# A change to a kernel

A Trainium2 kernel in raw Bass. Each change is traced through the code before it is run; then its result is given, and at the end why.

## The kernel

This version passes the check below. Parts that the changes do not touch are left out, as marked.

~~~python
import concourse.bass as bass
from concourse import mybir
from contextlib import ExitStack
P = 128
EPS = 1e-5
DEN_EPS = 1e-6
def build(nc, x, Wq, bq, Wk, bk, Wv, bv, Wo, bo, g1, be1, g2, be2, W1, c1, W2, c2, gf, bef,
          ln_g, ln_b, bn_g, bn_b, bn_mean, bn_var, Wr, br, W_down, b_down, W_up, b_up, out):
    F32 = mybir.dt.float32
    F32R = mybir.dt.float32r
    I32 = mybir.dt.int32
    ALU = mybir.AluOpType
    ACT = mybir.ActivationFunctionType
    AX = mybir.AxisListType
    SEQS, S, D = x.shape
    L = Wq.shape[0]
    F = W1.shape[2]
    FC = F // P
# ... lines 19 to 25 left out
    with ExitStack() as ctx:
# ... lines 27 to 36 left out
        mean_mat = sb("mean_mat", [P, P], F32R)
        ones = sb("ones", [P, P])
        eps_col = sb("eps_col", [P, 1])
# ... lines 40 to 45 left out
        NVEC = 7 * L + FC * L + 6
        R_C1 = 7 * L
        R_FFN = R_C1 + FC * L
        cols = sb("cols", [P, NVEC])
        NLV = 7 + FC
# ... lines 51 to 54 left out
        z_hi = sb("z_hi", [P, SEQS, S], F32R)
# ... lines 56 to 58 left out
        raw_w2 = sb("raw_w2", [P, FC, D])
# ... lines 60 to 76 left out
        w2_sum = sb("w2_sum", [P, FC])
        w2_c = sb("w2_c", [P, FC, D])
        w2_hi = sb("w2_hi", [P, FC, D], F32R)
        w2_lo = sb("w2_lo", [P, FC, D], F32R)
# ... lines 81 to 86 left out
        c1_f = sb("c1_f", [P, FC])
        colb = sb("colb", [P, FC + 2])
        cb2 = sb("cb2", [P, 1])
# ... lines 90 to 103 left out
        sq1 = sb("sq1", [P, S])
        sq1_hi = sb("sq1_hi", [P, S], F32R)
        sq1_lo = sb("sq1_lo", [P, S], F32R)
        sq2 = sb("sq2", [P, S])
        sq2_hi = sb("sq2_hi", [P, S], F32R)
        sq2_lo = sb("sq2_lo", [P, S], F32R)
        lnv1 = sb("lnv1", [P, S])
        lnv2 = sb("lnv2", [P, S])
        rstd1 = sb("rstd1", [P, S])
        rstd2 = sb("rstd2", [P, S])
# ... lines 114 to 116 left out
        z2 = sb("z2", [P, S])
        hid = sb("hid", [P, FC, S])
        hid_hi = sb("hid_hi", [P, FC, S], F32R)
        hid_lo = sb("hid_lo", [P, FC, S], F32R)
# ... lines 121 to 126 left out
        up_ps = [ps(f"up_ps{i}", [P, S]) for i in range(2)]
        down_ps = ps("down_ps", [P, S])
        names = """pool_waited sp_waited x_in vec_in row_in fold_in const_ready
            kv_ps kvblk kvt_sb att_fold ffn_fold wqkv_split cg2_split wo_ready w1_split ffnw_split
            sq1hi_s sq1lo_s sq2hi_s sq2lo_s hid_hi_s hid_lo_s
# ... lines 132 to 136 left out
            den_ps den_sb rden_s qn att_done sq1_s var1 lnv1_s rstd1_s z1_s z1hi_s z1lo_s
            up gelu down sq2_s var2 lnv2_s rstd2_s z2_s z2hi_s state
# ... lines 139 to 151 left out
        ATT_STEPS, FFN_STEPS = 7, 7
        def dve_fold_att_first(dve, l, wait_free):
            a = l * ATT_STEPS
            dve.wait_ge(s["raw_loaded"], l * LOADS + LOADS)
            if wait_free:
                dve.wait_ge(s["attb_ps"], l)
                dve.wait_ge(s["attb_ready"], l * 5)
                dve.wait_ge(s["wqkv_split"], l * 2)
                dve.wait_ge(s["cg2_split"], l * 2)
            nc.vector.tensor_scalar(lv_a[:, :], layer_vecs[:, l, :], 1.0, None, ALU.mult).then_inc(s["att_fold"], 1)
            nc.vector.reduce_sum(wo_sum[:, :], raw_att[:, 3, :], AX.X).then_inc(s["att_fold"], 1)
            dve.wait_ge(s["att_fold"], a + 1)
            nc.vector.tensor_tensor(bo_be2[:, :], lv_a[:, V_BO:V_BO + 1], lv_a[:, V_BE2P:V_BE2P + 1],
                                    ALU.add).then_inc(s["att_fold"], 1)
            dve.wait_ge(s["att_fold"], a + 2)
            nc.vector.tensor_scalar(wo_sum[:, :], wo_sum[:, :], 1.0 / D, None,
                                    ALU.mult).then_inc(s["att_fold"], 1)
            nc.vector.tensor_scalar(be2_bc[:, :], ones[:, :], lv_a[:, V_BE2P:V_BE2P + 1], None,
                                    ALU.mult).then_inc(s["att_fold"], 1)
            nc.vector.tensor_scalar(fold_att[:, :], raw_att[:, 0:3, :], lv_a[:, V_G2P:V_G2P + 1], None,
                                    ALU.mult).then_inc(s["att_fold"], 1)
            nc.vector.tensor_scalar(fold_cg2[:, :], centre[:, :], lv_a[:, V_G2P:V_G2P + 1], None,
                                    ALU.mult).then_inc(s["att_fold"], 1)
        def dve_split_wqkv(dve, l, wait_free):
# ... lines 176 to 179 left out
            nc.vector.tensor_copy(wqkv_hi[:, :], fold_att[:, :]).then_inc(s["wqkv_split"], 1)
            dve.wait_ge(s["wqkv_split"], l * 2 + 1)
            nc.vector.tensor_tensor(wqkv_lo[:, :], fold_att[:, :], wqkv_hi[:, :].bitcast(F32),
                                    ALU.subtract).then_inc(s["wqkv_split"], 1)
        def dve_split_cg2(dve, l, wait_free):
            dve.wait_ge(s["att_fold"], l * ATT_STEPS + 7)
            if wait_free:
                dve.wait_ge(s["att_done"], l * SEQS)
            nc.vector.tensor_copy(cg2_hi[:, :], fold_cg2[:, :]).then_inc(s["cg2_split"], 1)
            dve.wait_ge(s["cg2_split"], l * 2 + 1)
            nc.vector.tensor_tensor(cg2_lo[:, :], fold_cg2[:, :], cg2_hi[:, :].bitcast(F32),
                                    ALU.subtract).then_inc(s["cg2_split"], 1)
        def dve_fold_wo(dve, l, wait_free):
# ... lines 193 to 195 left out
            nc.vector.tensor_scalar(wo_c[:, :], raw_att[:, 3, :], wo_sum[:, :], None,
                                    ALU.subtract).then_inc(s["wo_ready"], 1)
        def dve_fold_att_biases(dve, l, wait_free):
# ... lines 199 to 206 left out
            nc.vector.tensor_scalar(bkv1_bc[:, 0:D], BIAS[:, 0:D], 1.0, None, ALU.add).then_inc(s["attb_ready"], 1)
            nc.vector.tensor_copy(bkv1_bc[:, D:2 * D], BIAS[:, D:2 * D]).then_inc(s["attb_ready"], 1)
            nc.vector.tensor_copy(colb[:, :], COLB[:, 1:3 + FC]).then_inc(s["attb_ready"], 1)
            nc.vector.tensor_scalar(bq_f[:, 0:1], COLB[:, 0:1], lv_a[:, V_BQ:V_BQ + 1], None,
                                    ALU.add).then_inc(s["attb_ready"], 1)
            nc.vector.tensor_scalar(bq_f[:, 1:2], COLB[:, 0:1], lv_a[:, V_BQ:V_BQ + 1], 1.0,
                                    ALU.add, ALU.add).then_inc(s["attb_ready"], 1)
        def dve_fold_ffn_first(dve, l, wait_free):
            f = l * FFN_STEPS
# ... lines 216 to 220 left out
            nc.vector.tensor_scalar(lv_f[:, :], layer_vecs[:, l, :], 1.0, None, ALU.mult).then_inc(s["ffn_fold"], 1)
            nc.vector.reduce_sum(w2_sum[:, :], raw_w2[:, :, :], AX.X).then_inc(s["ffn_fold"], 1)
            dve.wait_ge(s["ffn_fold"], f + 1)
            nc.vector.tensor_tensor(c2_be1[:, :], lv_f[:, V_C2:V_C2 + 1], lv_f[:, V_BE1:V_BE1 + 1],
                                    ALU.add).then_inc(s["ffn_fold"], 1)
            dve.wait_ge(s["ffn_fold"], f + 2)
            nc.vector.tensor_scalar(w2_sum[:, :], w2_sum[:, :], 1.0 / D, None,
                                    ALU.mult).then_inc(s["ffn_fold"], 1)
            nc.vector.tensor_scalar(fold_w1[:, :], raw_w1[:, :], lv_f[:, V_G1:V_G1 + 1], None,
                                    ALU.mult).then_inc(s["ffn_fold"], 1)
            nc.vector.tensor_scalar(fold_cg1[:, :], centre[:, :], lv_f[:, V_G1:V_G1 + 1], None,
                                    ALU.mult).then_inc(s["ffn_fold"], 1)
            dve.wait_ge(s["ffn_fold"], f + 4)
            nc.vector.tensor_tensor(w2_c[:, :, :], raw_w2[:, :, :],
                                    w2_sum[:, :].unsqueeze(2).to_broadcast([P, FC, D]),
                                    ALU.subtract).then_inc(s["ffn_fold"], 1)
        def dve_split_w1(dve, l, wait_free):
            dve.wait_ge(s["ffn_fold"], l * FFN_STEPS + 5)
            if wait_free:
                dve.wait_ge(s["up"], l * SEQS * FC)
            nc.vector.tensor_copy(w1_hi[:, :], fold_w1[:, :]).then_inc(s["w1_split"], 1)
            dve.wait_ge(s["w1_split"], l * 2 + 1)
            nc.vector.tensor_tensor(w1_lo[:, :], fold_w1[:, :], w1_hi[:, :].bitcast(F32),
                                    ALU.subtract).then_inc(s["w1_split"], 1)
        def dve_split_ffn(dve, l, wait_free):
            dve.wait_ge(s["ffn_fold"], l * FFN_STEPS + 7)
# ... lines 247 to 251 left out
            nc.vector.tensor_tensor(cg1_lo[:, :], fold_cg1[:, :], cg1_hi[:, :].bitcast(F32),
                                    ALU.subtract).then_inc(s["ffnw_split"], 1)
            dve.wait_ge(s["ffnw_split"], l * 4 + 2)
            nc.vector.tensor_tensor(w2_lo[:, :, :], w2_c[:, :, :], w2_hi[:, :, :].bitcast(F32),
                                    ALU.subtract).then_inc(s["ffnw_split"], 1)
        def dve_fold_c1(dve, l, wait_free):
            dve.wait_ge(s["attb_ready"], l * 5 + 5)
            if wait_free:
                dve.wait_ge(s["gelu"], l * SEQS * FC)
            nc.vector.tensor_tensor(c1_f[:, :], colb[:, 1:1 + FC], lv_f[:, V_C1:V_C1 + FC],
                                    ALU.add).then_inc(s["c1_ready"], 1)
        def dve_fold_cb2(dve, l, wait_free):
            if wait_free:
                dve.wait_ge(s["sq2_s"], l * SEQS)
                dve.wait_ge(s["z2_s"], l * SEQS)
            nc.vector.tensor_copy(cb2[:, :], colb[:, 1 + FC:2 + FC]).then_inc(s["cb2_ready"], 1)
        def pe_fold_biases(pe, l, wait_free):
# ... lines 269 to 276 left out
            pe.wait_ge(s["ffn_fold"], l * FFN_STEPS + 3)
            for j in range(FC):
                nc.tensor.matmul(COLB[:, 2 + j:3 + j], raw_w1[:, j * P:(j + 1) * P], lv_f[:, V_BE1:V_BE1 + 1],
                                 start=True, stop=True)
            nc.tensor.matmul(COLB[:, 2 + FC:3 + FC], centre[:, :], c2_be1[:, :],
# ... lines 282 to 309 left out
        with nc.Block() as block:
            @block.sync
            def _(sp):
# ... lines 313 to 316 left out
                sp.dma_start(vec_rows[R_C1:R_C1 + FC * L, :],
# ... lines 318 to 336 left out
            def _(pool):
# ... lines 338 to 341 left out
                nc.gpsimd.memset(eps_col[:, :], EPS).then_inc(c, 1)
# ... lines 343 to 354 left out
                nc.gpsimd.tensor_tensor(centre[:, :], ident[:, :], mean_f32[:, :], ALU.subtract).then_inc(c, 1)
                nc.gpsimd.memset(kv1[:, :, 2 * D:2 * D + 1], 1.0).then_inc(c, 1)
                nc.gpsimd.tensor_copy(mean_mat[:, :], mean_f32[:, :]).then_inc(c, 1)
            @block.scalar
            def _(act):
                act.wait_ge(s["const_ready"], 13)
                act.wait_ge(s["stats"], SEQS * TT)
                nc.scalar.activation(std_x[:, :], mv[:, :, 1], ACT.Sqrt, bias=eps_col[:, :]).then_inc(s["rstd_x"], 1)
                act.wait_ge(s["stats"], SEQS * TT + 2)
                nc.scalar.activation(t_x[:, :], t_x[:, :], ACT.Sqrt, bias=eps_col[:, :]).then_inc(s["rstd_x"], 1)
                act.wait_ge(s["cols_ready"], 1)
                nc.scalar.activation(bn_v[:, 0:1], cols[:, R_FFN + 5:R_FFN + 6], ACT.Sqrt, bias=eps_col[:, :]).then_inc(s["rstd_x"], 1)
                for b in range(SEQS):
                    act.wait_ge(s["zin_ps"], b + 1)
                    nc.scalar.activation(z_hi[:, b, :], kv_ps[b % 2][:, :, :], ACT.Identity).then_inc(s["zin_hi"], 1)
                    act.wait_ge(s["zff_ps"], b + 1)
                    nc.scalar.activation(zf_fm[:, b, :], up_ps[b % 2][:, :], ACT.Identity,
                                         scale=cols[:, R_FFN:R_FFN + 1], bias=cols[:, R_FFN + 1:R_FFN + 2],
                                         accum_out=zf_sum[:, b:b + 1]).then_inc(s["zff"], 1)
                act.wait_ge(s["logit"], 3)
                nc.scalar.activation(lg_e[:, :], lg[:, :], ACT.Exp, bias=r_cols[:, 0:1],
                                     accum_out=r_cols[:, 1:2]).then_inc(s["softmax_e"], 1)
                act.wait_ge(s["gate_bc_r"], 1)
                for b in range(SEQS):
                    act.wait_ge(s["eh_ps"], b + 1)
                    act.wait_ge(e_in[b % 2], 64 * (b // 2 + 1))
                    nc.scalar.activation(e_hid[:, b % 2, :], q_ps[0:HID, :] if b % 2 else att_ps[0:HID, :], ACT.Relu,
                                         bias=eb_down[:, b % 2:b % 2 + 1]).then_inc(s["eh"], 1)
                    act.wait_ge(s["ey"], b + 1)
                    nc.scalar.activation(gate_tm[:, b, :, :], e_y[:, b % 2, :], ACT.Silu,
                                         scale=gate_bc[:, b:b + 1]).then_inc(s["gated"], 1)
            @block.tensor
            def _(pe):
# ... lines 388 to 390 left out
                for b in range(SEQS):
                    pe.wait_ge(s["xn"], 8 * b + 8)
                    if b >= 2:
                        pe.wait_ge(s["state"], b - 1)
# ... lines 395 to 400 left out
                    for t in range(TT):
                        last = nc.tensor.transpose(up_ps[b % 2][:, t * P:(t + 1) * P],
# ... lines 403 to 406 left out
                nc.tensor.matmul(down_ps[0:SEQS, 0:E], z_bn[:, :], wr_sb[:, :], start=True, stop=True).then_inc(s["logit_ps"], 1)
# ... lines 408 to 410 left out
                nc.tensor.matmul(down_ps[:, 0:SEQS], ones[0:SEQS, :], gate_d[:, :], start=True, stop=True).then_inc(s["gate_ps"], 1)
                pe.wait_ge(s["gate_bc_r"], 1)
                for b in range(SEQS):
# ... lines 414 to 419 left out
                    for t in range(TT):
                        last = nc.tensor.matmul(up_ps[b % 2][:, t * P:(t + 1) * P], e_hid[:, b % 2, t * P:(t + 1) * P],
# ... lines 422 to 424 left out
            def _(dve):
# ... lines 426 to 436 left out
                nc.vector.tensor_tensor(t_x[:, :], r_x[:, :], r_x[:, :], ALU.mult).then_inc(s["fstd"], 1)
                dve.wait_ge(s["fstd"], 1)
                nc.vector.tensor_tensor(t_x[:, :], t_x[:, :], mv[:, :, 1], ALU.mult).then_inc(s["stats"], 1)
# ... lines 440 to 442 left out
                nc.vector.tensor_tensor(r_f[:, :], t_x[:, :], r_x[:, :], ALU.mult).then_inc(s["fstd"], 1)
# ... lines 444 to 453 left out
                nc.vector.tensor_copy(layer_vecs[:, 0:L, V_C1:V_C1 + FC],
                                      cols[:, R_C1:R_C1 + FC * L].rearrange("p (l j) -> p l j", l=L)).then_inc(s["lv_ready"], 1)
# ... lines 456 to 465 left out
                for b in range(SEQS):
                    if b >= 2:
                        dve.wait_ge(s["zff_ps"], b - 1)
                    for t in range(TT):
                        i = b * TT + t
                        nc.vector.tensor_scalar(xn_tm[:, b % 2, t * D:(t + 1) * D], x_tm[:, b, t, :], mv[:, i, 0:1],
                                                r_x[:, i:i + 1], ALU.subtract, ALU.mult).then_inc(s["xn"], 1)
                        nc.vector.tensor_scalar(zf_tm[:, b % 2, t * D:(t + 1) * D], x_tm[:, b, t, :], mv[:, i, 0:1],
                                                r_f[:, i:i + 1], ALU.subtract, ALU.mult).then_inc(s["xn"], 1)
                    if b >= 1:
                        c = b - 1
                        dve.wait_ge(s["zin_hi"], c + 1)
                        nc.vector.tensor_tensor(z_lo[:, c, :], kv_ps[c % 2][:, :, :], z_hi[:, c, :].bitcast(F32),
                                                ALU.subtract).then_inc(s["state"], 1)
                c = SEQS - 1
                dve.wait_ge(s["zin_hi"], c + 1)
                nc.vector.tensor_tensor(z_lo[:, c, :], kv_ps[c % 2][:, :, :], z_hi[:, c, :].bitcast(F32),
                                        ALU.subtract).then_inc(s["state"], 1)
# ... lines 484 to 488 left out
                nc.vector.tensor_scalar(z_bn[:, :], zf_sum[:, :], 1.0 / S, None, ALU.mult).then_inc(ch, 1)
                dve.wait_ge(ch, 2)
                nc.vector.tensor_scalar(z_bn[:, :], z_bn[:, :], cols[:, R_FFN + 4:R_FFN + 5], bn_v[:, 1:2],
                                        ALU.subtract, ALU.mult).then_inc(ch, 1)
                dve.wait_ge(ch, 3)
                nc.vector.tensor_scalar(z_bn[:, :], z_bn[:, :], cols[:, R_FFN + 2:R_FFN + 3],
                                        cols[:, R_FFN + 3:R_FFN + 4], ALU.mult, ALU.add).then_inc(ch, 1)
                lgs = s["logit"]
                dve.wait_ge(s["logit_ps"], 1)
                nc.vector.tensor_tensor(lg[:, :], down_ps[0:SEQS, 0:E], br_bc[:, :], ALU.add).then_inc(lgs, 1)
                dve.wait_ge(lgs, 1)
                nc.vector.reduce_max(r_cols[:, 2:3], lg[:, :], AX.X).then_inc(lgs, 1)
                dve.wait_ge(lgs, 2)
                nc.vector.tensor_scalar(r_cols[:, 0:1], r_cols[:, 2:3], -1.0, None, ALU.mult).then_inc(lgs, 1)
                dve.wait_ge(s["softmax_e"], 1)
                nc.vector.reciprocal(r_cols[:, 3:4], r_cols[:, 1:2]).then_inc(lgs, 1)
                dve.wait_ge(lgs, 4)
                nc.vector.tensor_scalar(lg_e[:, :], lg_e[:, :], r_cols[:, 3:4], None, ALU.mult).then_inc(lgs, 1)
                dve.wait_ge(lgs, 5)
                pm = s["pmax_r"]
                nc.vector.reduce_max(r_cols[:, 4:5], lg_e[:, :], AX.X).then_inc(pm, 1)
                dve.wait_ge(pm, 1)
                nc.vector.tensor_scalar(gate_d[:, :], ident[0:SEQS, 0:SEQS], r_cols[:, 4:5], None, ALU.mult).then_inc(pm, 2)
                nc.vector.tensor_scalar(lg[:, :], lg_e[:, :], r_cols[:, 4:5], None, ALU.is_equal).then_inc(lgs, 1)
                dve.wait_ge(lgs, 6)
                nc.vector.tensor_tensor(lg[:, :], lg[:, :], expert_m8[:, :], ALU.mult).then_inc(lgs, 1)
                dve.wait_ge(lgs, 7)
                nc.vector.tensor_reduce(r_cols[:, 5:6], lg[:, :], AX.X, ALU.min).then_inc(lgs, 1)
                dve.wait_ge(lgs, 8)
                nc.vector.tensor_scalar(expert_i[:, :], r_cols[:, 5:6], float(E), None, ALU.add).then_inc(s["routed"], 1)
                dve_fold_att_biases(dve, 0, False)
                dve.wait_ge(s["attb_ready"], 5)
                nc.vector.tensor_copy(cb1[:, :], colb[:, 0:1]).then_inc(s["cb1_ready"], 1)
                dve_fold_c1(dve, 0, False)
                dve_fold_cb2(dve, 0, False)
                dve.wait_ge(s["gate_ps"], 1)
                nc.vector.tensor_copy(gate_bc[:, :], down_ps[:, 0:SEQS]).then_inc(s["gate_bc_r"], 1)
                for b in range(SEQS):
                    dve.wait_ge(s["ey_ps"], b + 1)
                    dve.wait_ge(e_in[b % 2], 64 * (b // 2 + 1))
                    if b >= 2:
                        dve.wait_ge(s["gated"], b - 1)
                    nc.vector.tensor_tensor(e_y[:, b % 2, :].rearrange("p (t d) -> p t d", d=D),
                                            up_ps[b % 2][:, :].rearrange("p (t d) -> p t d", d=D),
                                            eb_up[:, b % 2, :].unsqueeze(1).to_broadcast([P, TT, D]),
                                            ALU.add).then_inc(s["ey"], 1)
        def three_pass(dst, w_hi, w_lo, a_hi, a_lo, start, stop):
            nc.tensor.matmul(dst, w_hi, a_hi, start=start, stop=False)
            nc.tensor.matmul(dst, w_lo, a_hi, start=False, stop=False)
            return nc.tensor.matmul(dst, w_hi, a_lo, start=False, stop=stop)
        def is_unit(u):
            return not isinstance(u, int) or 0 <= u < UNITS
        def after_first(u):
            return not isinstance(u, int) or u > 0
        def is_layer(l):
            return not isinstance(l, int) or l < L
        def pe_kv(pe, u, b):
            pe.wait_ge(s["state"], u + 1)
            if after_first(u):
                pe.wait_ge(s["kv_biased"], u * 2)
            for t in range(TT):
                a_hi, a_lo = z_hi[:, b, t * P:(t + 1) * P], z_lo[:, b, t * P:(t + 1) * P]
                dst = kv_ps[t // 2][:, t % 2, :]
                nc.tensor.matmul(dst, a_hi, wqkv_hi[:, D:3 * D], start=True, stop=False)
                nc.tensor.matmul(dst, a_hi, wqkv_lo[:, D:3 * D], start=False, stop=False)
                last = nc.tensor.matmul(dst, a_lo, wqkv_hi[:, D:3 * D], start=False, stop=True)
                if t % 2:
                    last.then_inc(s["kvproj"], 1)
        def pe_q(pe, u, b):
            if after_first(u):
                pe.wait_ge(s["qphi"], u)
            three_pass(q_ps[:, :], wqkv_hi[:, 0:D], wqkv_lo[:, 0:D], z_hi[:, b, :], z_lo[:, b, :],
                       True, True).then_inc(s["qproj"], 1)
        def pe_kv_ksum(pe, u):
            pe.wait_ge(s["kphi"], u + 1)
            if after_first(u):
                pe.wait_ge(s["kvo_sb"], u)
            for t in range(TT):
                last = nc.tensor.matmul(KV_KSUM, k_phi[:, t, :], kv1[:, t, D:2 * D + 1], start=(t == 0), stop=(t == TT - 1))
            last.then_inc(s["kv_ps"], 1)
        def pe_kv_transpose(pe, u):
            pe.wait_ge(s["kvblk"], u + 1)
            nc.tensor.transpose(KVT, kv_blk[:, :], ident[:, :]).then_inc(s["kvt_ps"], 1)
        def pe_kvo_den(pe, u):
# ... lines 573 to 580 stand in the diff
                pe.wait_ge(s["z1_s"], u)
            three_pass(att_ps[:, :], cg2_hi[:, :], cg2_lo[:, :], z_hi[:, b, :], z_lo[:, b, :], True, False)
# ... lines 583 to 607 stand in the diff
                three_pass(up_ps[j % 2][:, :], w1_hi[:, j * P:(j + 1) * P], w1_lo[:, j * P:(j + 1) * P],
                           z1_hi[:, b % 2, :], z1_lo[:, b % 2, :], True, True).then_inc(s["up"], 1)
        def pe_down(pe, u, b):
            if after_first(u):
                pe.wait_ge(s["z2_s"], u)
            three_pass(down_ps[:, :], cg1_hi[:, :], cg1_lo[:, :], z1_hi[:, b % 2, :], z1_lo[:, b % 2, :], True, False)
            for j in range(FC):
                pe.wait_ge(s["hid_lo_s"], u * FC + j + 1)
                last = three_pass(down_ps[:, :], w2_hi[:, j, :], w2_lo[:, j, :], hid_hi[:, j, :], hid_lo[:, j, :],
                                  False, j == FC - 1)
            last.then_inc(s["down"], 1)
        def pe_period(pe, l, b):
            p = l * SEQS + b
            att, ffn, ln1, ln2, proj = is_unit(p), is_unit(p - 2), is_unit(p - 1), is_unit(p - 3), is_unit(p + 1)
            if ffn:
                if b == 2:
                    pe.wait_ge(s["w1_split"], l * 2 + 2)
                pe_up(pe, p - 2, b)
            if att:
                if b == SEQS - 1:
# ... lines 628 to 639 stand in the diff
                pe_kv(pe, p + 1, (b + 1) % SEQS)
            if att:
                if b == 0:
                    pe.wait_ge(s["wo_ready"], l + 1)
                pe_kvo_den(pe, p)
            if proj:
                pe_q(pe, p + 1, (b + 1) % SEQS)
            if ffn:
                if b == 2:
                    pe.wait_ge(s["ffnw_split"], l * 4 + 4)
                pe_down(pe, p - 2, b)
            if att:
                if b == 0:
                    pe.wait_ge(s["cg2_split"], l * 2 + 2)
                pe_att(pe, p, b)
            if b == SEQS - 2 and is_layer(l + 1):
                pe_fold_biases(pe, l + 1, True)
        def act_period(act, l, b):
            p = l * SEQS + b
            att, ffn, ln1, ln2, proj = is_unit(p), is_unit(p - 2), is_unit(p - 1), is_unit(p - 3), is_unit(p + 1)
            u, v = p - 2, p - 3
            if ffn:
                if b == 2:
                    act.wait_ge(s["c1_ready"], l + 1)
                for j in range(FC):
                    act.wait_ge(s["up"], u * FC + j + 1)
                    if after_first(u):
                        act.wait_ge(s["hid_lo_s"], (u - 1) * FC + j + 1)
# ... lines 668 to 689 stand in the diff
                act.wait_ge(s["den_sb"], p + 1)
                if after_first(p):
                    act.wait_ge(s["qn"], p)
                nc.scalar.activation(rden[:, :], den[:, :], ACT.Exp, scale=-1.0).then_inc(s["rden_s"], 1)
            if proj:
                act.wait_ge(s["kmin"], p + 2)
                if after_first(p + 1):
                    act.wait_ge(s["kphi"], p + 1)
                nc.scalar.activation(k_exp[:, :, :], k_min[:, :, :], ACT.Exp, bias=neg1_col[:, :]).then_inc(s["kexp"], 1)
                act.wait_ge(s["qmin"], p + 2)
                if after_first(p + 1):
                    act.wait_ge(s["qphi"], p + 1)
                nc.scalar.activation(q_exp[:, :], q_min[:, :], ACT.Exp).then_inc(s["qexp"], 1)
            nc.scalar.preload_act_table_set("gelu_and_others")
            if ffn:
                act.wait_ge(s["down"], u + 1)
                if b == 2:
                    act.wait_ge(s["cb2_ready"], l + 1)
                if after_first(u):
                    act.wait_ge(s["sq2lo_s"], u)
                nc.scalar.activation(sq2[:, :], down_ps[:, :], ACT.Square, bias=cb2[:, :]).then_inc(s["sq2_s"], 1)
            if att:
                act.wait_ge(s["att_done"], p + 1)
                if b == 0:
                    act.wait_ge(s["cb1_ready"], l + 1)
                if after_first(p):
                    act.wait_ge(s["sq1lo_s"], p)
                nc.scalar.activation(sq1[:, :], att_ps[:, :], ACT.Square, bias=cb1[:, :]).then_inc(s["sq1_s"], 1)
        def dve_kv_bias(dve, u):
            if after_first(u):
                dve.wait_ge(s["kv_ps"], u)
            for i in range(2):
                dve.wait_ge(s["kvproj"], u * 2 + i + 1)
# ... lines 723 to 728 stand in the diff
            nc.vector.tensor_scalar(k_min[:, :, :], kv1[:, :, 0:D], 1.0, None, ALU.min).then_inc(s["kmin"], 1)
        def dve_q_min(dve, u):
            dve.wait_ge(s["qproj"], u + 1)
# ... lines 732 to 742 stand in the diff
            if after_first(u):
                dve.wait_ge(s["qn"], u)
            nc.vector.scalar_tensor_tensor(q_phi[:, :], q_ps[:, :], bq_f[:, 1:2], q_exp[:, :],
                                           ALU.add, ALU.max).then_inc(s["qphi"], 1)
        def dve_blocks(dve, u):
            dve.wait_ge(s["kv_ps"], u + 1)
            if after_first(u):
                dve.wait_ge(s["den_ps"], u)
            nc.vector.tensor_scalar(ksum_blk[:, :], head_mask[:, :], KV_KSUM[:, D:D + 1], None, ALU.mult).then_inc(s["ksumblk"], 1)
            nc.vector.tensor_tensor(kv_blk[:, :], KV_KSUM[:, 0:D], head_mask[:, :], ALU.mult).then_inc(s["kvblk"], 1)
        def dve_kvt(dve, u):
            dve.wait_ge(s["kvt_ps"], u + 1)
            if after_first(u):
                dve.wait_ge(s["kvo_ps"], u)
            nc.vector.tensor_copy(kvT_blk[:, :], KVT).then_inc(s["kvt_sb"], 1)
        def dve_kvo(dve, u):
            dve.wait_ge(s["kvo_ps"], u + 1)
            if after_first(u):
                dve.wait_ge(s["att_done"], u)
            nc.vector.tensor_copy(kvo[:, :], KVO).then_inc(s["kvo_sb"], 1)
        def dve_period(dve, l, b):
            p = l * SEQS + b
            att, ffn, ln1, ln2, proj = is_unit(p), is_unit(p - 2), is_unit(p - 1), is_unit(p - 3), is_unit(p + 1)
            u, v = p - 2, p - 3
            fold = is_layer(l + 1)
            folded = not isinstance(l, int) or 0 < l < L
            if ln1:
                dve.wait_ge(s["sq1_s"], p)
# ... lines 771 to 776 stand in the diff
                dve_split_ffn(dve, l, True)
            if ffn:
                if after_first(u):
                    dve.wait_ge(s["down"], u)
                for j in range(FC):
                    dve.wait_ge(s["gelu"], u * FC + j + 1)
                    nc.vector.tensor_copy(hid_hi[:, j, :], hid[:, j, :]).then_inc(s["hid_hi_s"], 1)
            if att:
                dve_blocks(dve, p)
# ... lines 786 to 822 stand in the diff
            if b == SEQS - 3 and fold:
                dve_fold_att_first(dve, l + 1, True)
                dve_fold_ffn_first(dve, l + 1, True)
            if b == SEQS - 2 and fold:
                dve_split_wqkv(dve, l + 1, True)
            if b == SEQS - 1 and fold and att:
                dve_fold_wo(dve, l + 1, True)
            if ffn:
                dve.wait_ge(s["sq2_s"], u + 1)
                if after_first(u):
                    dve.wait_ge(s["var2"], u)
                nc.vector.tensor_copy(sq2_hi[:, :], sq2[:, :]).then_inc(s["sq2hi_s"], 1)
            if b == SEQS - 2 and fold:
                dve_fold_att_biases(dve, l + 1, True)
        def pool_period(pool, l, b):
# ... lines 838 to 849 stand in the diff
                for j in range(FC):
                    pool.wait_ge(s["hid_hi_s"], u * FC + j + 1)
                    nc.gpsimd.tensor_tensor(hid_lo[:, j, :], hid[:, j, :], hid_hi[:, j, :].bitcast(F32),
                                            ALU.subtract).then_inc(s["hid_lo_s"], 1)
            if ln1:
                pool.wait_ge(s["z1hi_s"], p)
                nc.gpsimd.tensor_tensor(z1_lo[:, (b - 1) % 2, :], z1[:, :], z1_hi[:, (b - 1) % 2, :].bitcast(F32),
                                        ALU.subtract).then_inc(s["z1lo_s"], 1)
            if ln2:
                pool.wait_ge(s["z2hi_s"], v + 1)
                nc.gpsimd.tensor_tensor(z_lo[:, (b - 3) % SEQS, :], z2[:, :], z_hi[:, (b - 3) % SEQS, :].bitcast(F32),
                                        ALU.subtract).then_inc(s["state"], 1)
            if ffn:
                pool.wait_ge(s["sq2hi_s"], u + 1)
                if after_first(u):
                    pool.wait_ge(s["var2"], u)
                nc.gpsimd.tensor_tensor(sq2_lo[:, :], sq2[:, :], sq2_hi[:, :].bitcast(F32),
                                        ALU.subtract).then_inc(s["sq2lo_s"], 1)
        with nc.Block() as block:
            def all_periods(eng, period):
                period(eng, -1, SEQS - 1)
                for b in range(SEQS):
                    period(eng, 0, b)
                with eng.Fori(1, L - 1) as l:
                    for b in range(SEQS):
                        period(eng, l, b)
                for b in range(SEQS + 3):
                    period(eng, L - 1 + b // SEQS, b % SEQS)
# ... lines 878 to 887 stand in the diff
                    sp.sem_inc(s["sp_waited"], 1)
                    load_layer(sp, l)
            @block.gpsimd
            def _(pool):
                all_periods(pool, pool_period)
            @block.tensor
            def _(pe):
                all_periods(pe, pe_period)
            @block.scalar
            def _(act):
                all_periods(act, act_period)
            @block.vector
            def _(dve):
                all_periods(dve, dve_period)
        h_tm = hid[:, :, :].rearrange("p b (t d) -> p b t d", d=D)
        y_tm = sb("y_tm", [P, 2, TT, D])
        f_st = sb("f_st", [P, SEQS * TT, 6])
        f_mv = sb("f_mv", [P, SEQS * TT, 2])
        f_std = sb("f_std", [P, SEQS * TT])
        f_r = sb("f_r", [P, SEQS * TT])
        g_hi, g_lo = cg2_hi, cg2_lo
        o_sent = [sem(f"o_sent{i}") for i in range(2)]
        with nc.Block() as block:
            @block.gpsimd
            def _(pool):
                f = s["fin"]
                nc.gpsimd.tensor_scalar(fold_cg2[:, :], ident[:, :], layer_vecs[:, L, V_G2P:V_G2P + 1], None,
                                        ALU.mult).then_inc(f, 1)
                nc.gpsimd.tensor_scalar(be2_bc[:, :], ones[:, :], layer_vecs[:, L, V_BE2P:V_BE2P + 1], None,
                                        ALU.mult).then_inc(f, 1)
                pool.wait_ge(f, 2)
                nc.gpsimd.tensor_copy(g_hi[:, :], fold_cg2[:, :]).then_inc(f, 1)
                pool.wait_ge(f, 3)
                nc.gpsimd.tensor_tensor(g_lo[:, :], fold_cg2[:, :], g_hi[:, :].bitcast(F32), ALU.subtract).then_inc(f, 1)
            @block.tensor
            def _(pe):
                pe.wait_ge(s["fin"], 4)
                nc.tensor.matmul(small_ps[:, 0:P], be2_bc[:, :], ident[:, :], start=True, stop=True).then_inc(s["bias_in"], 1)
                banks = [up_ps[0], up_ps[1]]
                for b in range(SEQS):
                    if b >= 2:
                        pe.wait_ge(s["htm"], b - 1)
                    for t in range(TT):
                        a_hi, a_lo = z_hi[:, b, t * P:(t + 1) * P], z_lo[:, b, t * P:(t + 1) * P]
                        dst = banks[b % 2][:, t * P:(t + 1) * P]
                        nc.tensor.matmul(dst, a_hi, g_hi[:, :], start=True, stop=False)
                        nc.tensor.matmul(dst, a_hi, g_lo[:, :], start=False, stop=False)
                        last = nc.tensor.matmul(dst, a_lo, g_hi[:, :], start=False, stop=True)
                    last.then_inc(s["htm_ps"], 1)
            @block.scalar
            def _(act):
                for b in range(SEQS):
                    act.wait_ge(s["fstd"], 3 + TT * (b + 1))
                    nc.scalar.activation(f_std[:, b * TT:(b + 1) * TT], f_mv[:, b * TT:(b + 1) * TT, 1], ACT.Sqrt,
                                         bias=eps_col[:, :]).then_inc(s["frstd"], 1)
            @block.vector
            def _(dve):
                dve.wait_ge(s["bias_in"], 1)
                nc.vector.tensor_copy(bkv1_bc[:, 0:P], small_ps[:, 0:P]).then_inc(s["zsum"], 1)
                dve.wait_ge(s["zsum"], 1)
                sc = s["eh"]
                sent = 0
                for b in range(SEQS + 1):
                    if b < SEQS:
                        dve.wait_ge(s["htm_ps"], b + 1)
                        nc.vector.tensor_tensor(h_tm[:, b % 4], up_ps[b % 2][:, :].rearrange("p (t d) -> p t d", d=D),
                                                bkv1_bc[:, 0:P].unsqueeze(1).to_broadcast([P, TT, D]),
                                                ALU.add).then_inc(s["htm"], 1)
                        dve.wait_ge(s["htm"], b + 1)
                        for t in range(TT):
                            nc.vector.bn_stats(f_st[:, b * TT + t, :], h_tm[:, b % 4, t, :]).then_inc(s["fstat"], 1)
                        for t in range(TT):
                            dve.wait_ge(s["fstat"], SEQS * TT + b * TT + t + 1)
                            nc.vector.bn_aggr(f_mv[:, b * TT + t, :], f_st[:, b * TT + t, :]).then_inc(s["fstd"], 1)
                    if b >= 1:
# ... lines 963 to 970 left out
                        for t in range(TT):
                            i = c * TT + t
                            nc.vector.tensor_scalar(y[:, t, :], h_tm[:, c % 4, t, :], f_mv[:, i, 0:1], f_r[:, i:i + 1],
                                                    ALU.subtract, ALU.mult).then_inc(s["z1hi_s"], 1)
                        dve.wait_ge(s["z1hi_s"], UNITS + TT * (c + 1))
                        nc.vector.tensor_tensor(y, y, gf_bc[:, :].unsqueeze(1).to_broadcast([P, TT, D]), ALU.mult).then_inc(s["z2hi_s"], 1)
                        dve.wait_ge(s["z2hi_s"], UNITS + 3 * c + 1)
                        nc.vector.tensor_tensor(y, y, bef_bc[:, :].unsqueeze(1).to_broadcast([P, TT, D]), ALU.add).then_inc(s["z2hi_s"], 1)
                        dve.wait_ge(s["z2hi_s"], UNITS + 3 * c + 2)
                        nc.vector.tensor_tensor(y, y, gate_tm[:, c], ALU.mult).then_inc(s["z2hi_s"], 1)
                        dve.wait_ge(s["z2hi_s"], UNITS + 3 * c + 3)
                        nc.vector.tensor_tensor(y, y, x_tm[:, c], ALU.add).then_inc(s["out_sent"], 1)
# ... lines 983 to 1007 left out
~~~

## The check

Each version is built for the chip and then run in the instruction-level simulator with its race detector on. The run must end, and the outputs must be finite and agree with the reference within bounds. A version can fail by a data race, a semaphore race, a deadlock, NaN or inf, wrong values, a read of memory that it has not written, or a refusal by the build. The simulator fills memory that was never written with NaN and refuses most reads of bytes that still belong to an earlier tile.

## Change 1, to the kernel above

~~~diff
--- before.py
+++ after.py
@@ -573,8 +573,8 @@
             pe.wait_ge(s["kvt_sb"], u + 1)
             nc.tensor.matmul(KVO, kvT_blk[:, :], wo_c[:, :], start=True, stop=True).then_inc(s["kvo_ps"], 1)
             pe.wait_ge(s["qphi"], u + 1)
-            if is_unit(u - 3):
-                pe.wait_ge(s["lnv2_s"], u - 2)
+            if is_unit(u - 1):
+                pe.wait_ge(s["lnv1_s"], u)
             nc.tensor.matmul(up_ps[1][:, :], ksum_blk[:, :], q_phi[:, :], start=True, stop=True).then_inc(s["den_ps"], 1)
         def pe_att(pe, u, b):
             if after_first(u):
@@ -583,25 +583,24 @@
             pe.wait_ge(s["kvo_sb"], u + 1)
             pe.wait_ge(s["qn"], u + 1)
             nc.tensor.matmul(att_ps[:, :], kvo[:, :], q_n[:, :], start=False, stop=True).then_inc(s["att_done"], 1)
+        def pe_var2(pe, u):
+            if is_unit(u + 1):
+                pe.wait_ge(s["gelu"], (u + 2) * FC - 1)
+            pe.wait_ge(s["sq2lo_s"], u + 1)
+            nc.tensor.matmul(up_ps[0][:, :], mean_mat[:, :], sq2_hi[:, :], start=True, stop=False)
+            nc.tensor.matmul(up_ps[0][:, :], mean_mat[:, :], sq2_lo[:, :], start=False, stop=True).then_inc(s["var2"], 1)
         def pe_var1(pe, u):
             if is_unit(u - 1):
-                pe.wait_ge(s["gelu"], u * FC - 1)
-            pe.wait_ge(s["sq1hi_s"], u + 1)
-            nc.tensor.matmul(up_ps[0][:, :], mean_mat[:, :], sq1_hi[:, :], start=True, stop=False)
+                pe.wait_ge(s["gelu"], u * FC)
             pe.wait_ge(s["sq1lo_s"], u + 1)
-            nc.tensor.matmul(up_ps[0][:, :], mean_mat[:, :], sq1_lo[:, :], start=False, stop=True).then_inc(s["var1"], 1)
-        def pe_var2(pe, u):
-            if is_unit(u + 1):
-                pe.wait_ge(s["gelu"], (u + 2) * FC)
-            pe.wait_ge(s["sq2hi_s"], u + 1)
-            nc.tensor.matmul(up_ps[1][:, :], mean_mat[:, :], sq2_hi[:, :], start=True, stop=False)
-            pe.wait_ge(s["sq2lo_s"], u + 1)
-            nc.tensor.matmul(up_ps[1][:, :], mean_mat[:, :], sq2_lo[:, :], start=False, stop=True).then_inc(s["var2"], 1)
+            nc.tensor.matmul(up_ps[1][:, :], mean_mat[:, :], sq1_hi[:, :], start=True, stop=False)
+            nc.tensor.matmul(up_ps[1][:, :], mean_mat[:, :], sq1_lo[:, :], start=False, stop=True).then_inc(s["var1"], 1)
         def pe_up(pe, u, b):
             pe.wait_ge(s["z1lo_s"], u + 1)
             if is_unit(u + 1):
                 pe.wait_ge(s["den_sb"], u + 2)
-            pe.wait_ge(s["lnv1_s"], u + 1)
+            if is_unit(u - 2):
+                pe.wait_ge(s["lnv2_s"], u - 1)
             for j in range(FC):
                 if j >= 2:
                     pe.wait_ge(s["gelu"], u * FC + j - 1)
@@ -628,12 +627,12 @@
                     if is_layer(l + 1):
                         pe.wait_ge(s["attb_ready"], l * 5 + 10)
                 pe_kv_ksum(pe, p)
+            if ln2:
+                pe_var2(pe, p - 3)
+            if att:
+                pe_kv_transpose(pe, p)
             if ln1:
                 pe_var1(pe, p - 1)
-            if att:
-                pe_kv_transpose(pe, p)
-            if ln2:
-                pe_var2(pe, p - 3)
             if proj:
                 if b == SEQS - 1:
                     pe.wait_ge(s["wqkv_split"], l * 2 + 4)
@@ -668,22 +667,22 @@
                     nc.scalar.activation(hid[:, j, :], up_ps[j % 2][:, :], ACT.Gelu,
                                          bias=c1_f[:, j:j + 1]).then_inc(s["gelu"], 1)
             nc.scalar.preload_act_table_set("natural_log_exp_and_others")
+            if ln2:
+                act.wait_ge(s["var2"], v + 1)
+                nc.scalar.activation(lnv2[:, :], up_ps[0][:, :], ACT.Ln, bias=eps_col[:, :]).then_inc(s["lnv2_s"], 1)
             if ln1:
                 act.wait_ge(s["var1"], p)
-                nc.scalar.activation(lnv1[:, :], up_ps[0][:, :], ACT.Ln, bias=eps_col[:, :]).then_inc(s["lnv1_s"], 1)
+                nc.scalar.activation(lnv1[:, :], up_ps[1][:, :], ACT.Ln, bias=eps_col[:, :]).then_inc(s["lnv1_s"], 1)
             if ln2:
-                act.wait_ge(s["var2"], v + 1)
-                nc.scalar.activation(lnv2[:, :], up_ps[1][:, :], ACT.Ln, bias=eps_col[:, :]).then_inc(s["lnv2_s"], 1)
+                act.wait_ge(s["lnv2_s"], v + 1)
+                if after_first(v):
+                    act.wait_ge(s["z2_s"], v)
+                nc.scalar.activation(rstd2[:, :], lnv2[:, :], ACT.Exp, scale=-0.5).then_inc(s["rstd2_s"], 1)
             if ln1:
                 act.wait_ge(s["lnv1_s"], p)
                 if after_first(p - 1):
                     act.wait_ge(s["z1_s"], p - 1)
                 nc.scalar.activation(rstd1[:, :], lnv1[:, :], ACT.Exp, scale=-0.5).then_inc(s["rstd1_s"], 1)
-            if ln2:
-                act.wait_ge(s["lnv2_s"], v + 1)
-                if after_first(v):
-                    act.wait_ge(s["z2_s"], v)
-                nc.scalar.activation(rstd2[:, :], lnv2[:, :], ACT.Exp, scale=-0.5).then_inc(s["rstd2_s"], 1)
             if att:
                 act.wait_ge(s["den_ps"], p + 1)
                 nc.scalar.activation(den[:, :], up_ps[1][:, :], ACT.Ln, bias=den_eps_col[:, :]).then_inc(s["den_sb"], 1)
@@ -723,6 +722,7 @@
                 nc.vector.tensor_tensor(kv1[:, 2 * i:2 * i + 2, 0:2 * D], kv_ps[i][:, :, :],
                                         bkv1_bc[:, :].unsqueeze(1).to_broadcast([P, 2, 2 * D]),
                                         ALU.add).then_inc(s["kv_biased"], 1)
+        def dve_k_min(dve, u):
             if after_first(u):
                 dve.wait_ge(s["kexp"], u)
             dve.wait_ge(s["kv_biased"], u * 2 + 2)
@@ -732,11 +732,14 @@
             if after_first(u):
                 dve.wait_ge(s["qexp"], u)
             nc.vector.tensor_scalar(q_min[:, :], q_ps[:, :], bq_f[:, 0:1], 0.0, ALU.add, ALU.min).then_inc(s["qmin"], 1)
-        def dve_phi(dve, u):
+        def dve_k_phi(dve, u, between=None):
             dve.wait_ge(s["kexp"], u + 1)
             nc.vector.tensor_scalar(k_exp[:, :, :], k_exp[:, :, :], -1.0, 1.0, ALU.add, ALU.add).then_inc(s["kexpm1"], 1)
+            if between:
+                between()
             dve.wait_ge(s["kexpm1"], u + 1)
             nc.vector.tensor_tensor(k_phi[:, :, :], k_exp[:, :, :], kv1[:, :, 0:D], ALU.max).then_inc(s["kphi"], 1)
+        def dve_q_phi(dve, u):
             dve.wait_ge(s["qexp"], u + 1)
             nc.vector.tensor_scalar(q_exp[:, :], q_exp[:, :], -1.0, 1.0, ALU.add, ALU.add).then_inc(s["qexpm1"], 1)
             dve.wait_ge(s["qexpm1"], u + 1)
@@ -771,6 +774,9 @@
                 if after_first(p - 1):
                     dve.wait_ge(s["var1"], p - 1)
                 nc.vector.tensor_copy(sq1_hi[:, :], sq1[:, :]).then_inc(s["sq1hi_s"], 1)
+                dve.wait_ge(s["sq1hi_s"], p)
+                nc.vector.tensor_tensor(sq1_lo[:, :], sq1[:, :], sq1_hi[:, :].bitcast(F32),
+                                        ALU.subtract).then_inc(s["sq1lo_s"], 1)
             if b == 0 and folded:
                 dve_split_cg2(dve, l, True)
             if b == 2 and folded:
@@ -786,37 +792,44 @@
                 dve_kvt(dve, p)
             if proj:
                 dve_kv_bias(dve, p + 1)
+            if ln2:
+                dve.wait_ge(s["rstd2_s"], v + 1)
+                if after_first(v):
+                    dve.wait_ge(s["state"], v + SEQS)
+                nc.vector.scalar_tensor_tensor(z2[:, :], down_ps[:, :], cb2[:, :], rstd2[:, :],
+                                               ALU.add, ALU.mult).then_inc(s["z2_s"], 1)
+            if proj:
+                dve_k_min(dve, p + 1)
             if ln1:
                 dve.wait_ge(s["rstd1_s"], p)
                 if after_first(p - 1):
                     dve.wait_ge(s["z1lo_s"], p - 1)
                 nc.vector.scalar_tensor_tensor(z1[:, :], att_ps[:, :], cb1[:, :], rstd1[:, :],
                                                ALU.add, ALU.mult).then_inc(s["z1_s"], 1)
+            if ln2:
+                dve.wait_ge(s["z2_s"], v + 1)
+                nc.vector.tensor_copy(z_hi[:, (b - 3) % SEQS, :], z2[:, :]).then_inc(s["z2hi_s"], 1)
+            if proj:
+                dve_q_min(dve, p + 1)
+            if ln1:
                 dve.wait_ge(s["z1_s"], p)
                 if is_unit(p - 3):
                     dve.wait_ge(s["down"], p - 2)
                 nc.vector.tensor_copy(z1_hi[:, (b - 1) % 2, :], z1[:, :]).then_inc(s["z1hi_s"], 1)
             if att and b == 0 and folded:
                 nc.vector.tensor_copy(cb1[:, :], colb[:, 0:1]).then_inc(s["cb1_ready"], 1)
-            if att:
-                dve_kvo(dve, p)
-            if ln2:
-                dve.wait_ge(s["rstd2_s"], v + 1)
-                if after_first(v):
-                    dve.wait_ge(s["state"], v + SEQS)
-                nc.vector.scalar_tensor_tensor(z2[:, :], down_ps[:, :], cb2[:, :], rstd2[:, :],
-                                               ALU.add, ALU.mult).then_inc(s["z2_s"], 1)
-                dve.wait_ge(s["z2_s"], v + 1)
-                nc.vector.tensor_copy(z_hi[:, (b - 3) % SEQS, :], z2[:, :]).then_inc(s["z2hi_s"], 1)
             if b == 2 and folded:
                 dve_fold_cb2(dve, l, True)
-            if proj:
-                dve_q_min(dve, p + 1)
             if att:
                 dve.wait_ge(s["rden_s"], p + 1)
+                if after_first(p):
+                    dve.wait_ge(s["att_done"], p)
                 nc.vector.tensor_tensor(q_n[:, :], q_phi[:, :], rden[:, :], ALU.mult).then_inc(s["qn"], 1)
             if proj:
-                dve_phi(dve, p + 1)
+                dve_k_phi(dve, p + 1, (lambda: dve_kvo(dve, p)) if att else None)
+                dve_q_phi(dve, p + 1)
+            elif att:
+                dve_kvo(dve, p)
             if b == 1 and folded:
                 dve_fold_c1(dve, l, True)
                 dve_split_w1(dve, l, True)
@@ -838,12 +851,6 @@
             p = l * SEQS + b
             ffn, ln1, ln2 = is_unit(p - 2), is_unit(p - 1), is_unit(p - 3)
             u, v = p - 2, p - 3
-            if ln1:
-                pool.wait_ge(s["sq1hi_s"], p)
-                if after_first(p - 1):
-                    pool.wait_ge(s["var1"], p - 1)
-                nc.gpsimd.tensor_tensor(sq1_lo[:, :], sq1[:, :], sq1_hi[:, :].bitcast(F32),
-                                        ALU.subtract).then_inc(s["sq1lo_s"], 1)
             if ffn:
                 if after_first(u):
                     pool.wait_ge(s["down"], u)
@@ -878,10 +885,11 @@
             @block.sync
             def _(sp):
                 with sp.Fori(1, L) as l:
+                    splits, steps = l * 2, l * FFN_STEPS
+                    sp.wait_ge(s["wqkv_split"], splits)
                     sp.wait_ge(s["wo_ready"], l)
-                    sp.wait_ge(s["wqkv_split"], l * 2)
                     sp.sem_inc(s["sp_waited"], 1)
-                    sp.wait_ge(s["ffn_fold"], l * FFN_STEPS)
+                    sp.wait_ge(s["ffn_fold"], steps)
                     sp.wait_ge(s["attb_ps"], l)
                     sp.sem_inc(s["sp_waited"], 1)
                     sp.wait_ge(s["ffnb_ps"], l)
~~~

### Trace

**1. Hunks.**
- `pe_kvo_den`: the guard before the den matmul into `up_ps[1]` becomes `lnv1_s >= u`.
- `pe_var2`: now uses `up_ps[0]`, with gelu threshold `(u+2)*FC-1`. `pe_var1`: now uses `up_ps[1]`, with gelu threshold `u*FC`. Both wait only for the lo half.
- `pe_up`: its `lnv1_s` wait becomes `lnv2_s >= u-1`.
- `pe_period`: the order is var2, transpose, var1.
- ACT: `lnv2` reads bank 0 and comes first, `lnv1` reads bank 1; the two rstd Exps swap.
- DVE helpers: `dve_k_min` and `dve_k_phi`/`dve_q_phi` are split out, with `between`.
- DVE period: `sq1_lo` arrives from Pool; z2, k_min, z1, z_hi, q_min, z1_hi and kvo move; `q_n` gains `att_done >= p`.
- Pool loses `sq1_lo`. SP hoists two expressions and swaps two waits.

**2. Bank 0 (`up_ps[0]`), period p.** Writers are the even j of up(p-2), then var2(p-3). The last even gelu is j=FC-2, count (p-2)*FC+FC-1 = (p-1)*FC-1. var2 with u=p-3 waits `(u+2)*FC-1`, the same number. This needs even FC; FC is not printed as a number, but `h_tm[:, b % 4]` on `hid` suggests 4. At p=3 and FC=4 it waits for 7, and unit 1's j=2 gelu makes 7. Next, up(p-1) in period p+1 waits `lnv2_s >= u-1` = p-2, which is lnv2(p-3). That closes the reuse.

**3. Bank 0 at the edges.** At p=3, up(1) has no lnv2 wait (u-2=-1). The previous occupant is up(0), read through gelu 3. PE passed var1(1) in period 2 with `gelu >= 4`, so it is ordered. At p=UNITS+2, var2(UNITS-1) has no gelu wait. The previous occupant is var2(UNITS-2), read by lnv2. down(UNITS-1) waited `z2_s >= UNITS-1`; z2(UNITS-2) waited on rstd2, which waited on lnv2. Ordered by semaphores.

**4. Bank 1 (`up_ps[1]`).** Occupants are the odd j of up(p-2), var1(p-1), den(p). var1 with u=p-1 waits gelu (p-1)*FC, exactly the last gelu of unit p-2. den(p) waits `lnv1_s >= p`, which is lnv1(p-1). up(p-1) in the next period waits `den_sb >= u+2` = p+1, which is den(p). At p=1 var1(0) follows den(0) without a gelu wait. It does wait `sq1lo_s >= 1`, reached through sq1(0), `att_done`, `qn`, `rden_s`, `den_sb`. At p=UNITS+1 up(UNITS-1) has no den wait. The last occupant is var1(UNITS-1), and `z1lo_s >= UNITS` descends from z1, rstd1 and lnv1. Ordered.

**5. Dropped hi waits.** Does `sq2lo_s >= u+1` prove `sq2_hi`? Pool waits `sq2hi_s >= u+1` before it. For sq1, DVE waits `sq1hi_s >= p` before `sq1_lo`. Both closed.

**6. `sq1_lo` on DVE.** The removed Pool block held `sq1hi_s >= p` and `var1 >= p-1`. The first is restated; the second stands above the `sq1_hi` copy on the same queue, so the old matmul reads are complete. ACT's overwrite of `sq1` waits `sq1lo_s >= p`, which covers both DVE reads. The form (F32 in, `bitcast(F32)` in, F32R out) matches `w1_lo`, already on VectorE. `sq1lo_s` in the printed lines now has DVE as its only incrementer.

**7. ACT buffers.** `lnv2(v)` overwrites what rstd2(v-1) read. var2(v) follows sq2(v), then down(v), which waited `z2_s >= v`, and z2(v-1) needed rstd2(v-1). `lnv1` has the same chain through att(p-1)'s `z1_s >= p-1`. The rstd outputs keep their z-waits.

**8. z2 and z1.** z2 moved up: it waits `rstd2_s >= v+1` and `state >= v+SEQS`, the latter meaning Pool's z_lo(v-1) is done. Its source, down_ps(p-3), survives because down(p-2) waits `z2_s >= p-2`. The `z_hi` copy waits `z2_s >= v+1`. Its slot (b-3)%SEQS is not the slot of kv/q(p+1) or att(p), and unit p-3's readers finished before its own var2. z1_hi keeps `z1_s >= p` and `down >= p-2`. The cb1 copy follows that z1 wait. cb2 at b=2 waits `z2_s >= l*SEQS`, and z2 of unit l*SEQS-1 is issued earlier in that period.

**9. kvo after q_n.** Does q_n now overwrite what att(p-1) reads? The new `att_done >= p` closes it. kvo keeps its own `att_done` and `kvo_ps` waits. `k_phi` still waits `kexpm1` after `between()`. q_phi waits `qn >= p+1`, and qn(p) followed the den matmul. KVO's next risk is kv_ksum(p+1), which waits `kvo_sb >= p+1`; pe_fold_biases sits after pe_att, which waits `kvo_sb >= p+1`. The placement of KVO and BIAS is left out.

**10. k_min split.** `kexp >= u` and `kv_biased >= 2u+2` remain in it. ACT's k_exp waits `kmin >= p+2`, issued by DVE before it waits for kexp.

**11. Deadlock, middle period.**
- DVE's early work (sq1 hi/lo, hid_hi, blocks) needs the previous period's sq1, plus gelu and ksum.
- PE then has var2 (sq2lo from the previous period), transpose (kvblk), var1 (sq1lo), and kv(p+1) with no new wait.
- ACT's lnv2, lnv1 and both rstd follow. DVE runs kvt, kv_bias, z2, k_min and z1.
- PE's kvo_den needs kvt_sb, the old qphi and lnv1, all available, and then q(p+1).
- DVE's q_min needs q(p+1). q_n needs rden, which ACT runs before k_exp.
- k_exp has kmin, then `kexp` frees k_phi and kvo; kvo frees att.
- down needs z2_s and Pool's hid_lo, neither behind att.

Pool waits z1hi then z2hi, both before q_n on DVE. No cycle.

**12. Ends.** p=-1: att is false, so `between` is None and DVE runs kv_bias(0), k_min, q_min, k_phi and q_phi. p=UNITS-1: proj is false and the `elif att` branch runs kvo, which att needs. p=UNITS: var1(UNITS-1) waits gelu (UNITS-1)*FC, supplied by unit UNITS-2. p=UNITS+2 has only ln2 work.

**13. SP.** Both waits still precede the first `sem_inc`, so their order is immaterial. `splits` and `steps` are recomputed inside each trip.

**14. Weighing.** The riskiest new access is var1 writing `up_ps[1]` between the last odd gelu and den. It is closed by `pe.wait_ge(s["gelu"], u * FC)` and `pe.wait_ge(s["lnv1_s"], u)`. The q_n overwrite is closed by its added `att_done` wait. Nothing printed leaves an access unordered; the forecast is a pass, with the unseen PSUM aliases as residual risk.

Verdict before the run: it passes the check (chance of passing: 88 in 100).

### Result

The version passed the check.

## Why change 1 passed

A near version deadlocked:

~~~text
DeadlockException: Deadlock detected!
simulate(): machine quiescent with 39 timeline(s) still parked — deadlock:
  core 0 I-1614: parked on SemWait { wait: SyncWait { sync_type: semaphore, id: 188, ant_name: Some("lnv2_s"), wait_mode: sem_ge_imm, wait_value: Some(1), wait_reg: None }, receive_overhead_ns: 29 }
  core 0 I-3714: parked on SemWait { wait: SyncWait { sync_type: semaphore, id: 183, ant_name: Some("up"), wait_mode: sem_ge_imm, wait_value: Some(5), wait_reg: None }, receive_overhead_ns: 4 }
[cut]
~~~

From that version to this one:

~~~diff
--- before.py
+++ after.py
@@ -600,6 +600,6 @@
             if is_unit(u + 1):
                 pe.wait_ge(s["den_sb"], u + 2)
-            if after_first(u):
-                pe.wait_ge(s["lnv2_s"], u)
+            if is_unit(u - 2):
+                pe.wait_ge(s["lnv2_s"], u - 1)
             for j in range(FC):
                 if j >= 2:
@@ -886,8 +886,9 @@
             def _(sp):
                 with sp.Fori(1, L) as l:
+                    splits, steps = l * 2, l * FFN_STEPS
+                    sp.wait_ge(s["wqkv_split"], splits)
                     sp.wait_ge(s["wo_ready"], l)
-                    sp.wait_ge(s["wqkv_split"], l * 2)
                     sp.sem_inc(s["sp_waited"], 1)
-                    sp.wait_ge(s["ffn_fold"], l * FFN_STEPS)
+                    sp.wait_ge(s["ffn_fold"], steps)
                     sp.wait_ge(s["attb_ps"], l)
                     sp.sem_inc(s["sp_waited"], 1)
~~~

PE issues `pe_up(pe, p - 2, b)` at the top of a period and `pe_var2(pe, p - 3)` later. Since var2 and lnv2 moved to `up_ps[0]`, up needs a guard that the last Ln there has been read. A guard on `lnv2_s` can name the previous period's Ln at the latest.

In this version `pe.wait_ge(s["lnv2_s"], u - 1)` means lnv2(u-2), made in period p-1 from a var2 already issued. That is also the latest var2 in bank 0 before up(u), so the wait is both satisfiable and sufficient.

The near version waited `lnv2_s >= u` under `after_first(u)`. At u=1, period 3, it asks for 1, which is lnv2(0). That comes from var2(0), behind the same `pe_up` on PE. The message shows one wait parked on `lnv2_s` for 1 and another on `up` for 5. With FC=4 the latter is unit 1's first gelu, 1*4+0+1, which ACT must pass before lnv2(0). The engines are not named, so PE and ACT are the likely owners. The cycle follows from program order in the code.

The other half of the swap holds too: `pe.wait_ge(s["gelu"], u * FC)` guards var1 in `up_ps[1]`, `lnv1_s >= u` guards den, and `den_sb >= u + 2` guards the next up. The differing SP lines keep the same waits before the same increment. The simulator pass settles nothing about the chip.

The trace in hindsight. The forecast was right. Steps 2 to 4 decided it. Step 2 ties the new `pe_up` threshold to lnv2 of the preceding period, which is exactly what separates this version from the deadlocked one. Step 11 begins its walk at var2 and leaves out the `lnv2_s` wait in `pe_up`, the one edge that closed a cycle in the near version; step 2 supplies it. Step 2's guess that FC is 4 is confirmed by the parked `up` value of 5, so var2's threshold does name the last even gelu. Step 9's KVO and BIAS placement rested on left-out lines; the pass shows no race there in the simulator.

To carry over. When a PSUM bank's use is moved within a software-pipelined period, convert each reuse wait into a unit and a period, and check that nothing its producer depends on is issued behind that wait on the same engine, and that the wait covers the bank's last reader.
